# A change to a kernel

A Trainium2 kernel in Tile for eight cores. Each change is traced through the code before it is run; then its result is given, and at the end why.

## The inputs

From the reference program:

~~~python
kernel_name = 'mk_adj_resnorm_d1_adj_r2_c1aaba'
~~~

The reference program's inputs, by name, type and shape, before any split over the cores:

~~~text
x: bfloat16 [32, 256, 64]
adj: bfloat16 [32, 256, 256]
L0_gnn_W_pre: bfloat16 [128, 64]
L0_gnn_b_pre: bfloat16 [64]
L0_gnn_W_post: bfloat16 [832, 64]
L0_gnn_b_post: bfloat16 [64]
~~~

## The kernel

This version passes the check below. Lines that stand in the diff are not repeated here, as marked.

~~~python
import numpy as np
import ml_dtypes
from concourse import mybir
ALU = mybir.AluOpType
ACT = mybir.ActivationFunctionType
AX = mybir.AxisListType
BF = mybir.dt.bfloat16
F32 = mybir.dt.float32
I16 = mybir.dt.int16
U16 = mybir.dt.uint16
U32 = mybir.dt.uint32
G, N, D = 4, 256, 64
BS, NQ, NJ = 13, 5, 4
NB = NQ * NJ
SW = 80
KEXP = 19
F0 = 25
LEAD = 1.0625
CS = 2.0 ** -8 * (1 - 2.0 ** -7)
C0 = 32768.0 + 9.0
# ... lines 21 to 28 stand in the diff
        "adj": (("core_a", "core_b", "hbm"), None, None),
    }
def kernel(tc, ins, outs):
    nc = tc.nc
    x, adj = ins["x"], ins["adj"]
    wpre, bpre = ins["L0_gnn_W_pre"], ins["L0_gnn_b_pre"]
    wpost, bpost = ins["L0_gnn_W_post"], ins["L0_gnn_b_post"]
    out = outs[0]
    cb = np.zeros((128, 256 + 64), np.float32)
    cb[:, 0:256] = np.repeat(BS - 1 - np.arange(64) // NQ, NJ)[None, :]
    ic = np.eye(64) - 1.0 / 64
    for h in range(2):
        cb[64 * h:64 * h + 64, 256:] = ic
    cbt = nc.inline_tensor(cb.astype(ml_dtypes.bfloat16), name="cb")
    idt = nc.inline_tensor(np.eye(128, dtype=ml_dtypes.bfloat16), name="idt")
    sel = np.zeros((128, 2, 128), np.float32)
    for g2 in range(2):
        for j in range(128):
            sel[g2 * 64 + j % 64, g2, j] = 1.0 if j < 64 else -1.0
    selt = nc.inline_tensor(sel.reshape(128, 256), name="sel")
    ET = mybir.EngineType
    with (
        tc.tile_pool(name="sb", bufs=1) as sb,
        tc.tile_pool(name="wk", bufs=2) as wk,
        tc.psum_pool(name="ps", bufs=2) as psp,
        tc.psum_pool(name="sp", bufs=3) as spp,
        tc.manual_schedule(engines={ET.PE, ET.Activation, ET.DVE, ET.Pool}),
    ):
        def ps(shape, dtype=F32):
            return psp.tile(shape, dtype, name="ps", tag="ps", uniquify=True)
        def ps2(shape, dtype=F32):
            return spp.tile(shape, dtype, name="S", tag="S", uniquify=True)
        def tile(name, shape, dtype=BF):
            return sb.tile(shape, dtype, name=name)
        gp = nc.gpsimd
        xs = tile("xs", [128, 2, G, D])
        xv = x[:, :, :].rearrange("g (t p) c -> t p g c", t=2)
        nc.sync.dma_start(out=xs[:, 0], in_=xv[0])
        nc.scalar.dma_start(out=xs[:, 1], in_=xv[1])
        ident_ = tile("ident", [128, 128])
        nc.sync.dma_start(out=ident_[:], in_=idt[:, :])
        ident = ident_[:]
        wp2 = tile("wp2", [128, 2, D])
        nc.sync.dma_start(out=wp2[:, 0], in_=wpre[:, :])
        nc.sync.dma_start(out=wp2[0:64, 1], in_=wpre[64:128, :])
        cs = tile("cs", [128, cb.shape[1]])
        nc.sync.dma_start(out=cs[:], in_=cbt[:, :])
        nc.sync.dma_start(out=wp2[64:128, 1], in_=wpre[0:64, :])
        As = tile("As", [128, G, 2, N])
        for pr in range(2):
            nc.sync.dma_start(out=As[:, 2 * pr:2 * pr + 2].rearrange("p g t m -> p (g t) m"),
                              in_=adj[2 * pr:2 * pr + 2, :, :].rearrange("g (t p) m -> p (g t) m", t=2))
        w1p_ = [wp2[0:64, 0], wp2[64:128, 1]]
        w2p_ = [wp2[0:64, 1], wp2[64:128, 0]]
        rconst, icp = cs[:, 0:256], cs[:, 256:]
        wview = wpost[64:832, :].rearrange("(s p) c -> p s c", s=3)
        wab = tile("wab", [128, 6, D])
        nc.sync.dma_start(out=wab[:, 0:3], in_=wview[64:192])
        nc.sync.dma_start(out=wab[0:64, 3:6], in_=wview[0:64])
        nc.sync.dma_start(out=wab[64:128, 3:6], in_=wview[192:256])
        wz = tile("wz", [128, 512])
        nc.vector.memset(wz[:].bitcast(U32), 0)
        epsc = tile("epsc", [128, 1], F32)
        nc.vector.memset(epsc[:], EPS)
        warm = tile("warm", [128, 1], F32)
        nc.scalar.activation(out=warm[:], in_=epsc[:], func=ACT.Ln, bias=1.0)
        wm = ps([128, 512])
        def spin():
            nc.tensor.matmul(wm[:], lhsT=wz[:, 0:128], rhs=wz[:], start=True, stop=True)
        for i in range(6):
            spin()
        A1 = tile("A1", [128, G, 2, NJ, 2, SW])
        W = tile("W", [128, 2, 2, NJ, 2, SW])
        V6 = tile("V6", [128, 2, 64, NJ])
        VS = tile("VS", [128, 2, G, 128])
        xT = tile("xT", [128, 2, N])
        XB = tile("XB", [128, 2, 4, 2, 64])
        bd1 = tile("bd1", [128, 128])
        bd2 = tile("bd2", [128, 128])
        nid = tile("nid", [128, 128])
        bpr = tile("bpr", [128, 2, D])
        brow = tile("brow", [128, 192])
        wl = tile("wl", [64, 5, D], F32)
        ones = tile("ones", [128, 128])
        sgn = tile("sgn", [128, 1], F32)
        nc.vector.memset(bpr[:].rearrange("k a b -> k (a b)").bitcast(U32), 0)
        nc.vector.memset(bd1[:].bitcast(U32), 0)
        nc.vector.memset(bd2[:].bitcast(U32), 0)
        nc.vector.memset(A1[:].rearrange("p g t j c w -> p (g t j c) w")[:, :, 64:].bitcast(U32), 0)
        nc.vector.memset(W[:].rearrange("p a d j c w -> p (a d j c) w")[:, :, 64:].bitcast(U32), 0)
        nc.vector.memset(XB[:].rearrange("k a t g p -> k (a t g p)").bitcast(U32), 0)
        nc.vector.memset(brow[:].bitcast(U32), 0)
        nc.vector.memset(wl[:], 0.0)
        nc.vector.memset(ones[:], 1.0)
        nc.vector.memset(sgn[0:64], -BIG)
        nc.vector.memset(sgn[64:128], BIG)
        for h in range(2):
            gp.dma_start(out=bpr[0:1, h], in_=bpre[:].rearrange("(o d) -> o d", o=1))
        w3 = tile("w3", [64, 3, 3, D])
        for st in range(3):
            gp.dma_start(out=w3[:, st], in_=wview[64 * st:64 * st + 64])
        wx = tile("wx", [64, D])
        gp.dma_start(out=wx[:], in_=wpost[0:64, :])
        bpo = tile("bpo", [1, D])
        gp.dma_start(out=bpo[:], in_=bpost[:].rearrange("(o d) -> o d", o=1))
        bpc = tile("bpc", [64, 1])
        gp.dma_start(out=bpc[:], in_=bpre[:].rearrange("(d o) -> d o", o=1))
        sels = tile("sels", [128, 2, 128], F32)
        gp.dma_start(out=sels[:], in_=selt[:, :].rearrange("p (a b) -> p a b", a=2))
        lo, hi = slice(0, 64), slice(64, 128)
        nc.scalar.activation(out=bd2[hi, hi], in_=w2p_[1], func=ACT.Copy)
        nc.scalar.activation(out=bd1[lo, lo], in_=w1p_[0], func=ACT.Copy)
        nc.scalar.activation(out=nid[:], in_=ident, func=ACT.Copy, scale=-1.0)
        pt = ps([128, 2, 2, 128], BF)
        for pr in range(2):
            for t in range(2):
                nc.tensor.transpose(pt[:, pr, t, :], xs[:, t, 2 * pr:2 * pr + 2, :], ident)
# ... lines 146 to 165 stand in the diff
                nc.tensor.matmul(vn[:, kt, pr, :], lhsT=xT[:, pr, kt * 128:kt * 128 + 128], rhs=bd2[:], start=True, stop=True)
# ... lines 167 to 172 stand in the diff
        mab = tile("mab", [128, 2], F32)
        mq = tile("mq", [128, 2, 2], F32)
        rsc = tile("rsc", [128, 2, 2], F32)
        for s_ in range(1, BS):
            w_ = 256 - s_ * NB
            e = wk.tile([128, 2, w_], BF, name="cmp%d" % s_, tag="cmp", bufs=12)
# ... lines 179 to 301 stand in the diff
                for t in range(2):
                    nc.tensor.matmul(up[:, pr, t, :], lhsT=ones[:], rhs=bpr[:].rearrange("k g d -> k (g d)"), start=True, stop=False)
                    nc.tensor.matmul(up[:, pr, t, :], lhsT=xT[:, pr, t * 128:t * 128 + 128], rhs=bd1[:], start=False, stop=True)
            nc.scalar.activation(out=UU[:, :, :, 0], in_=up[:], func=ACT.Copy, scale=-1.0)
            gp.tensor_tensor(out=UU[:, :, :, 1], in0=UU[:, :, :, 0], in1=UU[:, :, :, 0], op=ALU.mult)
        dg = tile("dg", [128, 2, 2, 4], F32)
        rdg = tile("rdg", [128, 2, 4], F32)
        pe_ = tile("pe_", [128, 2, 4], F32)
# ... lines 310 to 316 stand in the diff
                for k in range(4):
                    for kt in range(2):
                        nc.tensor.matmul(dgp[:, 0, pr, k:k + 1], lhsT=AT[:, kt, 2 * pr + k // 2, (k % 2) * 128:(k % 2) * 128 + 128],
                                         rhs=ones[:, 0:1], start=(kt == 0), stop=(kt == 1))
                for k in range(4):
                    for kt in range(2):
# ... lines 323 to 343 stand in the diff
        MST = tile("MST", [128, 2, 2 * N])
        sq = tile("sq", [128, 2, 4, D], F32)
        vr0 = tile("vr0", [128, 2, 4, D], F32)
        sts = {}
        def st_mm(pr):
            st = sts[pr] = ps([128, 4, 128])
            for k in range(4):
# ... lines 351 to 378 stand in the diff
        wc = tile("wc", [128, 192])
# ... lines 380 to 584 stand in the diff
~~~

## The check

Each version is built for the chip and then run in the instruction-level simulator with its race detector on. The run must end, and the outputs must be finite and agree with the reference within bounds. A version can fail by a data race, a semaphore race, a deadlock, NaN or inf, wrong values, a read of memory that it has not written, or a refusal by the build. The simulator fills memory that was never written with NaN and refuses most reads of bytes that still belong to an earlier tile. Tile gives a tile its slot at its first write; tiles of one tag take their slots in the order in which the code first writes them, while other ready work may be reordered; a deadlock over slots is found when the kernel is built.

## Change 1, to the kernel above

~~~diff
--- before.py
+++ after.py
@@ -21,8 +21,6 @@
 BIG = 1.0e9
 AVG = 4.86
 EPS = 1e-5
-WARM = 6
-DIRECT = ()
 def input_shard_spec():
     return {
         "x": (("core_a", "core_b", "hbm"), None, None),
@@ -146,20 +144,14 @@
         spin()
         nc.vector.tensor_copy(out=xT[:].bitcast(U32), in_=pt[:].rearrange("k r t p -> k r (t p)").bitcast(U32))
         nc.scalar.activation(out=bd2[lo, lo], in_=w2p_[0], func=ACT.Copy)
-        vps = ps2([128, 2, 512])
-        vv = vps[:, :, 0:256].rearrange("k a (j m) -> k a j m", j=NJ)
+        vps = [ps2([128, 512]) for _ in range(2)]
+        vv = [v_[:, 0:256].rearrange("k (j m) -> k j m", j=NJ) for v_ in vps]
         for pr in range(2):
             for g2 in range(2):
                 r = slice(64 * g2, 64 * g2 + 64)
-                nc.tensor.matmul(vps[r, pr, 0:256], lhsT=w2p_[g2], rhs=xT[r, pr, :], start=True, stop=True)
-        nc.vector.tensor_copy(out=V6[:, 0], in_=vv[:, 0].rearrange("k j m -> k m j"))
-        nc.scalar.activation(out=V6[:, 1], in_=vv[:, 1].rearrange("k j m -> k m j"), func=ACT.Copy)
-        nc.scalar.activation(out=bd1[hi, hi], in_=w1p_[1], func=ACT.Copy)
-        AM = tile("AM", [128, G * NQ, N])
-        def build_a1(g, eng):
-            src = As[:, g].rearrange("p t (j w) -> p (t j) w", j=NJ).unsqueeze(2).to_broadcast([128, 2 * NJ, 2, 64])
-            eng.tensor_scalar(out=A1[:, g].rearrange("p t j c w -> p (t j) c w")[:, :, :, 0:64], in0=src,
-                              scalar1=0.0, scalar2=LEAD, op0=ALU.is_gt, op1=ALU.mult)
+                nc.tensor.matmul(vps[pr][r, 0:256], lhsT=w2p_[g2], rhs=xT[r, pr, :], start=True, stop=True)
+        nc.vector.tensor_copy(out=V6[:, 0], in_=vv[0].rearrange("k j m -> k m j"))
+        nc.scalar.activation(out=V6[:, 1], in_=vv[1].rearrange("k j m -> k m j"), func=ACT.Copy)
         vn = ps([128, 2, 2, 128])
         for kt in range(2):
             for pr in range(2):
@@ -167,6 +159,36 @@
         vnv = vn[:].rearrange("m k r (g d) -> m k (r g) d", g=2)
         nc.scalar.activation(out=VS[:, :, :, 0:64], in_=vnv, func=ACT.Copy)
         nc.scalar.activation(out=VS[:, :, :, 64:128], in_=vnv, func=ACT.Square)
+        nc.scalar.activation(out=bd1[hi, hi], in_=w1p_[1], func=ACT.Copy)
+        AM = tile("AM", [128, G * NQ, N])
+        AT = tile("AT", [128, 2, G, N])
+        aps = {}
+        def build_a1(g, eng):
+            src = As[:, g].rearrange("p t (j w) -> p (t j) w", j=NJ).unsqueeze(2).to_broadcast([128, 2 * NJ, 2, 64])
+            eng.tensor_scalar(out=A1[:, g].rearrange("p t j c w -> p (t j) c w")[:, :, :, 0:64], in0=src,
+                              scalar1=0.0, scalar2=LEAD, op0=ALU.is_gt, op1=ALU.mult)
+        def copy(eng, dst, src):
+            if eng == "v":
+                nc.vector.tensor_copy(out=dst.bitcast(U32), in_=src.bitcast(U32))
+            else:
+                nc.scalar.activation(out=dst, in_=src, func=ACT.Copy)
+        def at_mm(h):
+            aps[h] = ps([128, 2, 2, 2, 128], BF)
+            for g in range(2):
+                for kt in range(2):
+                    for t in range(2):
+                        nc.tensor.transpose(aps[h][:, kt, g, t, :], As[:, 2 * h + g, t, kt * 128:kt * 128 + 128], ident)
+        def at_evac(h, eng):
+            copy(eng, AT[:, :, 2 * h:2 * h + 2, :].rearrange("k a g n -> k a (g n)"), aps[h][:].rearrange("k a g t p -> k a (g t p)"))
+        def am_mm(t_, u0, u1):
+            for u in range(u0, u1):
+                pr_, k_ = divmod(u, 2 * NQ)
+                kt, g2 = divmod(k_, 2)
+                for t in range(2):
+                    src = A1[:, 2 * pr_ + g2, t].rearrange("p j c w -> p (j c w)").rearrange("p (k q) -> p q k", q=NQ)[:, kt]
+                    nc.tensor.transpose(t_[:, u - u0, t, :], src, ident)
+        def am_evac(t_, u0, u1, eng):
+            copy(eng, AM[:, u0:u1].rearrange("k u n -> k (u n)"), t_.rearrange("k u t p -> k (u t p)"))
         rk = ps([128, 2, 256])
         nc.tensor.matmul(rk[:], lhsT=ident, rhs=rconst.unsqueeze(1).to_broadcast([128, 2, 256]), start=True, stop=False)
         V8 = V6[:].rearrange("k a m j -> k a (m j)")
@@ -179,123 +201,112 @@
             nc.vector.tensor_tensor(out=e[:], in0=V8[:, :, s_ * NB:], in1=V8[:, :, 0:w_], op=ALU.is_ge)
             nc.tensor.matmul(rk[:, :, s_ * NB:], lhsT=ident, rhs=e[:], start=False, stop=False)
             nc.tensor.matmul(rk[:, :, 0:w_], lhsT=nid[:], rhs=e[:], start=False, stop=(s_ == BS - 1))
-            if s_ == 5:
+            if s_ == 4:
+                at_mm(0)
+                at_evac(0, "s")
+            if s_ in (5, 6):
+                nc.vector.tensor_reduce(out=mab[:, s_ - 5:s_ - 4], in_=vps[s_ - 5][:, 0:256], axis=AX.X, op=ALU.max, apply_absolute_value=True)
+            if s_ == 7:
+                nc.vector.tensor_scalar(out=mab[:], in0=mab[:], scalar1=1e-30, scalar2=LEAD / CS, op0=ALU.max, op1=ALU.mult)
+            if s_ == 8:
                 build_a1(0, nc.vector)
-            if s_ == 8:
-                build_a1(1, nc.vector)
-        nc.vector.tensor_reduce(out=mab[:], in_=vps[:, :, 0:256], axis=AX.X, op=ALU.max, apply_absolute_value=True)
-        nc.vector.tensor_scalar(out=mab[:], in0=mab[:], scalar1=1e-30, scalar2=LEAD / CS, op0=ALU.max, op1=ALU.mult)
-        nc.vector.tensor_scalar(out=mq[:, 0], in0=mab[:], scalar1=LEAD, scalar2=None, op0=ALU.mult)
-        nc.vector.tensor_scalar(out=mq[:, 1], in0=mab[:], scalar1=-LEAD, scalar2=None, op0=ALU.mult)
-        nc.vector.reciprocal(out=rsc[:], in_=mq[:])
-        def am_mm(t_, u0, u1):
-            for u in range(u0, u1):
-                pr_, k_ = divmod(u, 2 * NQ)
-                kt, g2 = divmod(k_, 2)
-                for t in range(2):
-                    src = A1[:, 2 * pr_ + g2, t].rearrange("p j c w -> p (j c w)").rearrange("p (k q) -> p q k", q=NQ)[:, kt]
-                    nc.tensor.transpose(t_[:, u - u0, t, :], src, ident)
-        def am_evac(t_, u0, u1, eng):
-            src, dst = t_.rearrange("k u t p -> k (u t p)"), AM[:, u0:u1].rearrange("k u n -> k (u n)")
-            if eng == "v":
-                nc.vector.tensor_copy(out=dst.bitcast(U32), in_=src.bitcast(U32))
-            else:
-                nc.scalar.activation(out=dst, in_=src, func=ACT.Copy)
-        am0 = ps2([128, 8, 2, 128], BF)
-        am_mm(am0[:, 0:4], 0, 4)
-        am_mm(am0[:, 4:8], 4, 8)
+            if s_ == 9:
+                nc.vector.tensor_scalar(out=mq[:, 0], in0=mab[:], scalar1=LEAD, scalar2=None, op0=ALU.mult)
+                nc.vector.tensor_scalar(out=mq[:, 1], in0=mab[:], scalar1=-LEAD, scalar2=None, op0=ALU.mult)
+            if s_ == 11:
+                nc.vector.reciprocal(out=rsc[:], in_=mq[:])
+        build_a1(1, nc.vector)
         step = float(KEXP * 128)
         top = float((F0 + KEXP * (BS - 1)) * 128)
         bot = float(F0 * 128)
         wt = tile("wt", [128, 2, NQ, 2, 2, D])
-        wpss = {}
-        def lead(pr, d, eng):
+        def lead(pr, d):
             rin = rk[:, pr].rearrange("k (m j) -> k j m", j=NJ)
-            o, sc, bi = W[:, pr, d, :, 0, 0:64].bitcast(I16), (step, -step)[d], (bot + 8, top + 8)[d]
-            if eng == "v":
-                nc.vector.tensor_scalar(out=o, in0=rin, scalar1=sc, scalar2=bi, op0=ALU.mult, op1=ALU.add)
-            else:
-                nc.scalar.activation(out=o, in_=rin, func=ACT.Copy, scale=sc, bias=bi)
+            nc.scalar.activation(out=W[:, pr, d, :, 0, 0:64].bitcast(I16), in_=rin, func=ACT.Copy,
+                                 scale=(step, -step)[d], bias=(bot + 8, top + 8)[d])
         def value(pr, d):
             nc.vector.scalar_tensor_tensor(
-                out=W[:, pr, d, :, 1, 0:64], in0=W[:, pr, d, :, 0, 0:64], scalar=rsc[:, d, pr:pr + 1], in1=vv[:, pr],
+                out=W[:, pr, d, :, 1, 0:64], in0=W[:, pr, d, :, 0, 0:64], scalar=rsc[:, d, pr:pr + 1], in1=vv[pr],
                 op0=ALU.mult, op1=ALU.mult)
-        def wt_mm(pr):
-            wpss[pr] = ps2([128, NQ, 2, 2, D], BF)
-            for kt in range(NQ):
+        def wt_mm(t_, pr, k0, k1):
+            for kt in range(k0, k1):
                 for d in range(2):
                     src = W[:, pr, d].rearrange("p j c w -> p (j c w)").rearrange("p (k q) -> p q k", q=NQ)[:, kt]
-                    nc.tensor.transpose(wpss[pr][:, kt, :, d, :], src, ident)
-        def wt_evac(pr, k0, k1, eng):
-            src, dst = wpss[pr][:, k0:k1], wt[:, pr, k0:k1]
-            if eng == "v":
-                nc.vector.tensor_copy(out=dst.rearrange("k q g d c -> k (q g d c)").bitcast(U32), in_=src.rearrange("k q g d c -> k (q g d c)").bitcast(U32))
+                    nc.tensor.transpose(t_[:, kt - k0, :, d, :], src, ident)
+        def wt_evac(t_, pr, k0, k1, eng):
+            copy(eng, wt[:, pr, k0:k1].rearrange("k q g d c -> k (q g d c)"), t_.rearrange("k q g d c -> k (q g d c)"))
+        fin, Ss, accs = {}, {}, {}
+        H2 = 2 * N
+        def group(c):
+            return (0, c, 10) if c < 10 else (1, c - 10, 6) if c < 16 else (2, c - 16, 6)
+        def cm(c):
+            grp, ch, _ = group(c)
+            h = grp - 1
+            full = grp == 0 or ch < 4
+            jh = ch % 2 if grp == 0 or not full else ch // 2
+            kts = (ch // 2,) if grp == 0 else (2 * (ch % 2), 2 * (ch % 2) + 1) if full else (4,)
+            if c == 21:
+                S = Ss[c] = [ps2([128, 512]) for _ in range(2)]
+                banks = [t_[:, 0:256] for t_ in S]
             else:
-                nc.scalar.activation(out=dst, in_=src, func=ACT.Copy)
-        lead(0, 0, "s")
-        lead(0, 1, "s")
-        value(0, 0)
-        value(0, 1)
-        wt_mm(0)
-        am_evac(am0[:, 0:4], 0, 4, "s")
-        lead(1, 0, "s")
-        lead(1, 1, "s")
-        am_evac(am0[:, 4:8], 4, 8, "v")
-        wt_evac(0, 0, 2, "v")
-        wt_evac(0, 2, 4, "s")
-        wt_evac(0, 4, 5, "v")
-        value(1, 0)
-        value(1, 1)
-        fin, Ss, accs = {}, {}, {}
-        def cm(c):
-            pr, ch = divmod(c, 2 * NQ)
-            kt, jh = ch // 2, ch % 2
-            S = Ss[c] = ps2([128, 2, 2, N])
-            for g2 in range(2):
-                for jj in range(2):
-                    j = 2 * jh + jj
-                    r = slice(32 * j, 32 * j + 32)
-                    nc.tensor.matmul(S[:, jj, g2, :], lhsT=wt[r, pr, kt, g2].rearrange("k d c -> k (d c)"),
-                                     rhs=AM[r, pr * 2 * NQ + kt * 2 + g2, :], start=True, stop=True,
-                                     tile_position=(32 * j, 0))
+                S = ps2([128, 2, 512])
+                Ss[c] = S[:] if full else S[:, :, 0:256]
+                banks = [S[:, jj] for jj in range(2)]
+            for i, kt in enumerate(kts):
+                for g2 in range(2):
+                    for jj in range(2):
+                        j = 2 * jh + jj
+                        r = slice(32 * j, 32 * j + 32)
+                        am, o = AM[r, (grp > 0) * 10 + kt * 2 + g2, :], banks[jj]
+                        if grp == 0:
+                            o = o[:, 256 * g2:256 * g2 + 256]
+                        else:
+                            am = am.rearrange("k (f t) -> k f t", t=4)[:, :, 2 * h:2 * h + 2]
+                            o = o[:, 256 * i + 128 * g2:256 * i + 128 * g2 + 128]
+                        nc.tensor.matmul(o, lhsT=wt[r, int(grp > 0), kt, g2].rearrange("k d c -> k (d c)"), rhs=am,
+                                         start=True, stop=True, tile_position=(32 * j, 0))
         def acc_tile(w_=4 * N):
             return wk.tile([128, w_], U16, name="acc%d" % w_, tag="acc%d" % w_, bufs=6)
-        def low(c):
-            return Ss[c][:].rearrange("p r g n -> p (r g n)").bitcast(U16).rearrange("p (f two) -> p f two", two=2)[:, :, 0]
+        def low(t_):
+            if len(t_.shape) == 2:
+                return t_.bitcast(U16).rearrange("p (f two) -> p f two", two=2)[:, :, 0]
+            return t_.bitcast(U16).rearrange("p b (f two) -> p b f two", two=2)[:, :, :, 0]
+        def vmax(w_, in0, in1):
+            na = acc_tile(w_)
+            nc.vector.tensor_tensor(out=na[:], in0=in0, in1=in1, op=ALU.max)
+            return na
+        def evacuate(w_, src):
+            a = acc_tile(w_)
+            nc.scalar.activation(out=a[:] if len(src.shape) == 2 else a[:].rearrange("p (b f) -> p b f", b=2), in_=low(src), func=ACT.Copy)
+            return a
         def ev(c):
-            if c % 10 == 9:
-                a = accs[c] = acc_tile(2 * N)
-                nc.scalar.activation(out=a[:], in_=low(c)[:, 2 * N:], func=ACT.Copy)
+            if c == 21:
+                accs[c] = evacuate(N, Ss[c][1][:, 0:256])
             else:
-                a = accs[c] = acc_tile()
-                nc.scalar.activation(out=a[:], in_=low(c), func=ACT.Copy)
+                accs[c] = evacuate(4 * N if Ss[c].shape[-1] == 512 else H2, Ss[c])
         def mg(c):
-            pr, ch = divmod(c, 2 * NQ)
+            grp, ch, n_ = group(c)
+            f = fin.get(grp)
             if ch == 0:
-                fin[pr] = accs[c]
-            elif ch < 9:
-                na = acc_tile()
-                nc.vector.tensor_tensor(out=na[:], in0=accs[c][:], in1=fin[pr][:], op=ALU.max)
-                fin[pr] = na
-            if ch == 8:
-                pre = acc_tile(2 * N)
-                nc.vector.tensor_tensor(out=pre[:], in0=fin[pr][:, 0:2 * N], in1=fin[pr][:, 2 * N:], op=ALU.max)
-                fin[pr] = pre
-            if ch == 9:
-                b, na = acc_tile(2 * N), acc_tile(2 * N)
-                nc.vector.tensor_tensor(out=b[:], in0=low(c)[:, 0:2 * N], in1=fin[pr][:], op=ALU.max)
-                nc.vector.tensor_tensor(out=na[:], in0=b[:], in1=accs[c][:], op=ALU.max)
-                fin[pr] = na
-        AT = tile("AT", [128, 2, G, N])
-        aps = {}
-        def at_mm(g):
-            aps[g] = ps([128, 2, 2, 128], BF)
-            for kt in range(2):
-                for t in range(2):
-                    nc.tensor.transpose(aps[g][:, kt, t, :], As[:, g, t, kt * 128:kt * 128 + 128], ident)
-        def at_evac(g):
-            nc.vector.tensor_copy(out=AT[:, :, g, :].bitcast(U32), in_=aps[g][:].rearrange("k a t p -> k a (t p)").bitcast(U32))
+                f = accs[c]
+            elif c == 21:
+                f = vmax(N, vmax(N, low(Ss[c][0][:, 0:256]), f[:])[:], accs[c][:])
+            elif accs[c].shape[-1] == 4 * N:
+                f = vmax(4 * N, accs[c][:], f[:])
+            else:
+                f = vmax(H2, accs[c][:], f[:])
+            if grp == 0 and ch == 9:
+                f = vmax(H2, f[:, 0:H2], f[:, H2:])
+            if grp and ch == 3:
+                v4 = f[:].rearrange("p (b i w) -> p b i w", b=2, i=2)
+                na = acc_tile(H2)
+                nc.vector.tensor_tensor(out=na[:].rearrange("p (b w) -> p b w", b=2), in0=v4[:, :, 0], in1=v4[:, :, 1], op=ALU.max)
+                f = na
+            if c in (15, 20):
+                f = vmax(N, f[:, 0:N], f[:, N:])
+            fin[grp] = f
         UU = tile("UU", [128, 2, 2, 2, 128])
+        US = tile("US", [128, 2, 2, 2, 2, 64])
         def u_mm():
             up = ps([128, 2, 2, 128])
             for pr in range(2):
@@ -310,7 +321,6 @@
         ld = tile("ld", [128, 2, 4], F32)
         amp = tile("amp", [128, 2, 4], F32)
         att = tile("att", [128, 2, 4], F32)
-        dia = tile("dia", [128, 2, 4, 128])
         def degrees():
             dgp = ps([128, 2, 2, 4])
             for pr in range(2):
@@ -323,21 +333,22 @@
                         nc.tensor.matmul(dgp[:, 1, pr, k:k + 1],
                                          lhsT=AT[:, kt, 2 * pr:2 * pr + 2, :].rearrange("k g n -> k (g n)").rearrange("k (p t) -> k t p", t=4)[:, k],
                                          rhs=ones[:, 0:1], start=(kt == 0), stop=(kt == 1))
+            return dgp
+        def degrees2(dgp):
             nc.vector.tensor_copy(out=dg[:], in_=dgp[:])
             gp.tensor_scalar(out=pe_[:], in0=dg[:, 0], scalar1=-1.0, scalar2=1.0, op0=ALU.mult, op1=ALU.add)
             gp.tensor_scalar(out=pe_[:], in0=pe_[:], scalar1=0.0, scalar2=None, op0=ALU.max)
+            for pr in range(2):
+                for g2 in range(2):
+                    for t in range(2):
+                        gp.tensor_scalar(out=US[:, pr, g2, t], in0=UU[:, pr, t, :, 64 * g2:64 * g2 + 64], scalar1=pe_[:, pr, 2 * g2 + t:2 * g2 + t + 1], scalar2=None, op0=ALU.mult)
+            nc.scalar.activation(out=ld[:], in_=dg[:, 1], func=ACT.Ln, bias=1.0)
             nc.vector.tensor_scalar(out=rdg[:], in0=dg[:, 0], scalar1=1.0, scalar2=None, op0=ALU.max)
+        def logs2():
             nc.vector.reciprocal(out=rdg[:], in_=rdg[:])
-            for pr in range(2):
-                for k in range(4):
-                    gp.tensor_scalar(out=dia[:, pr, k], in0=ident, scalar1=pe_[:, pr, k:k + 1], scalar2=None, op0=ALU.mult)
-        def logs():
-            nc.scalar.activation(out=ld[:], in_=dg[:, 1], func=ACT.Ln, bias=1.0)
-            warm2 = tile("warm2", [128, 1], F32)
-            nc.scalar.activation(out=warm2[:], in_=ld[:, 0, 0:1], func=ACT.Sqrt, scale=0.0)
-        def logs2():
             nc.vector.tensor_scalar(out=amp[:], in0=ld[:], scalar1=1.0 / AVG, scalar2=None, op0=ALU.mult)
             nc.vector.tensor_scalar(out=att[:], in0=ld[:], scalar1=EPS, scalar2=1.0 / AVG, op0=ALU.max, op1=ALU.mult)
+        def logs3():
             nc.vector.reciprocal(out=att[:], in_=att[:])
         PQ = tile("PQ", [128, 2, 4, 128], F32)
         MS = tile("MS", [128, 2, 4, 128])
@@ -351,28 +362,28 @@
                 g2, t = k // 2, k % 2
                 for kt in range(2):
                     nc.tensor.matmul(st[:, k, :], lhsT=AT[:, kt, 2 * pr + g2, t * 128:t * 128 + 128], rhs=VS[:, kt, 2 * pr + g2], start=(kt == 0), stop=False)
-                nc.tensor.matmul(st[:, k, :], lhsT=dia[:, pr, k], rhs=UU[:, pr, t, :, 64 * g2:64 * g2 + 64], start=False, stop=True)
+                nc.tensor.matmul(st[:, k, :], lhsT=ident, rhs=US[:, pr, g2, t].rearrange("p a d -> p (a d)"), start=False, stop=True)
         def st_pq(pr):
             nc.vector.tensor_tensor(out=PQ[:, pr], in0=sts[pr][:], in1=rdg[:, pr].unsqueeze(2).to_broadcast([128, 4, 128]), op=ALU.mult)
             P, Q = PQ[:, pr, :, 0:64], PQ[:, pr, :, 64:128]
             gp.tensor_tensor(out=sq[:, pr], in0=P, in1=P, op=ALU.mult)
             gp.tensor_tensor(out=vr0[:, pr], in0=Q, in1=sq[:, pr], op=ALU.subtract)
-            gp.tensor_scalar(out=vr0[:, pr], in0=vr0[:, pr], scalar1=0.0, scalar2=None, op0=ALU.max)
             gp.tensor_copy(out=MS[:, pr, :, 0:64], in_=P)
         def st_sqrt(pr):
-            nc.scalar.activation(out=MS[:, pr, :, 64:128], in_=vr0[:, pr], func=ACT.Sqrt, bias=epsc[:])
+            gp.tensor_scalar(out=vr0[:, pr], in0=vr0[:, pr], scalar1=0.0, scalar2=EPS, op0=ALU.max, op1=ALU.add)
+            gp.tensor_scalar(out=MS[:, pr, :, 64:128], in0=vr0[:, pr], scalar1=0.5, scalar2=None, op0=ALU.pow)
         def st_tr(pr):
             mp = sts[pr] = ps([128, 4, 128], BF)
             for k in range(4):
                 nc.tensor.transpose(mp[:, k, :], MS[:, pr, k, :], ident)
-        def st_out(pr):
-            nc.vector.tensor_copy(out=MST[:, pr].bitcast(U32), in_=sts[pr][:].rearrange("k a p -> k (a p)").bitcast(U32))
+        def st_out(pr, eng):
+            copy(eng, MST[:, pr], sts[pr][:].rearrange("k a p -> k (a p)"))
         cen = {}
-        def center(t, F_, P_, name):
+        def center(t, F_, P_, name, eng):
             sm = tile(name + "m", [P_, F_], F32)
             nc.vector.tensor_reduce(out=sm[:], in_=t, axis=AX.X, op=ALU.add)
             o = cen[name] = tile(name + "f", [P_, F_, D])
-            nc.vector.scalar_tensor_tensor(out=o[:], in0=sm[:].unsqueeze(2).to_broadcast([P_, F_, D]), scalar=-1.0 / 64, in1=t, op0=ALU.mult, op1=ALU.add)
+            eng.scalar_tensor_tensor(out=o[:], in0=sm[:].unsqueeze(2).to_broadcast([P_, F_, D]), scalar=-1.0 / 64, in1=t, op0=ALU.mult, op1=ALU.add)
         wae = tile("wae", [128, 192])
         w1T = tile("w1T", [64, 128])
         id2 = tile("id2", [64, 2, 64])
@@ -380,205 +391,238 @@
         dsc = tile("dsc", [128, 2, 2], F32)
         def flat(a):
             return a.rearrange("k s c -> k (s c)")
+        w1s = {}
         def weights1():
-            w1t = ps([64, 2, 64], BF)
+            w1t = w1s[0] = ps([64, 2, 64], BF)
             for h in range(2):
                 nc.tensor.transpose(w1t[:, h, :], w1p_[0], ident[0:64, 0:64])
-            nc.vector.tensor_copy(out=w1T[:], in_=w1t[:].rearrange("k h d -> k (h d)"))
-            dsp = ps([128, 2, 2])
+            dsp = w1s[1] = ps([128, 2, 2])
             for h in range(2):
                 nc.tensor.matmul(dsp[:, h, :], lhsT=sels[:, h, :], rhs=mab[:], start=True, stop=True)
-            nc.vector.tensor_scalar(out=dsc[:], in0=dsp[:], scalar1=2.0 ** -23 / LEAD, scalar2=None, op0=ALU.mult)
+        def weights1b():
+            nc.scalar.activation(out=w1T[:], in_=w1s[0][:].rearrange("k h d -> k (h d)"), func=ACT.Copy)
+            nc.scalar.activation(out=dsc[:], in_=w1s[1][:], func=ACT.Copy, scale=2.0 ** -23 / LEAD)
         def weights2():
             wsc = flat(cen["wl"][:, 0:3])
-            wcp = ps([128, 192])
+            wcp = w1s[2] = ps([128, 192])
             nc.tensor.matmul(wcp[:], lhsT=w1T[:], rhs=wsc, start=True, stop=False)
             nc.tensor.matmul(wcp[:, 0:64], lhsT=id2[:].rearrange("k a b -> k (a b)"), rhs=cen["wl"][:, 3], start=False, stop=True)
-            bp_ = ps([1, 192])
+            bp_ = w1s[3] = ps([1, 192])
             nc.tensor.matmul(bp_[:], lhsT=bpc[:], rhs=wsc, start=True, stop=False)
             nc.tensor.matmul(bp_[:, 0:64], lhsT=ones[0:64, 0:1], rhs=cen["wl"][:, 4], start=False, stop=True)
-            nc.vector.tensor_copy(out=wc[:], in_=wcp[:])
-            nc.scalar.activation(out=brow[0:1], in_=bp_[:], func=ACT.Copy)
+        def weights2b():
+            nc.scalar.activation(out=wc[:], in_=w1s[2][:], func=ACT.Copy)
+            nc.scalar.activation(out=brow[0:1], in_=w1s[3][:], func=ACT.Copy)
         O = [tile("O%d" % pr, [128, 4 * D]) for pr in range(2)]
-        every = [tile("ev%d" % pr, [128, 8, 4 * D]) for pr in range(2)]
-        ems, dms, Gps = {}, {}, {}
-        def decode(pr):
-            M = fin[pr]
-            dm = dms[pr] = wk.tile([128, 2, N], BF, name="dm", tag="dm")
-            em = ems[pr] = wk.tile([128, 2 * N], BF, name="em", tag="em")
+        every = [tile("ev%d" % k, [128, 8, (4, 2, 2)[k] * D]) for k in range(3)]
+        Os = [O[0][:], O[1][:, 0:2 * D], O[1][:, 2 * D:]]
+        ems, dms, Gps, Ys, Zs, vrs = {}, {}, {}, {}, {}, {}
+        pair_of, t_of = (0, 1, 1), ((0, 1, 2, 3), (0, 1), (2, 3))
+        def decode(k):
+            M, nt = fin[k], len(t_of[k])
+            n_ = 64 * nt
+            dm = dms[k] = wk.tile([128, 2 * n_], BF, name="dm%d" % k, tag="dm%d" % k, bufs=1)
+            em = ems[k] = wk.tile([128, 2 * n_], BF, name="em%d" % k, tag="em%d" % k, bufs=1)
             for g2 in range(2):
-                nc.vector.tensor_scalar(out=dm[:, g2], in0=M[:, g2 * N:g2 * N + N], scalar1=-C0, scalar2=dsc[:, g2, pr:pr + 1], op0=ALU.add, op1=ALU.mult)
+                nc.vector.tensor_scalar(out=dm[:, g2 * n_:g2 * n_ + n_], in0=M[:, g2 * n_:g2 * n_ + n_], scalar1=-C0,
+                                        scalar2=dsc[:, g2, pair_of[k]:pair_of[k] + 1], op0=ALU.add, op1=ALU.mult)
             nc.vector.tensor_scalar(out=em[:], in0=M[:], scalar1=0.0, scalar2=None, op0=ALU.is_equal)
-        def by4(a):
-            return a.rearrange("k (f t) -> k t f", t=4)
-        def go(pr, t):
-            return Gps[pr][:, t // 2, (t % 2) * 192:(t % 2) * 192 + 192]
-        def proj1(pr):
-            Gp = Gps[pr] = ps2([128, 2, 512])
-            for h in range(2):
-                nc.tensor.matmul(Gp[:, h, 0:384], lhsT=ones[:], rhs=brow[:].unsqueeze(1).to_broadcast([128, 2, 192]), start=True, stop=False)
-            for t in range(4):
-                nc.tensor.matmul(go(pr, t), lhsT=by4(MST[:, pr])[:, t], rhs=flat(cen["wab"][:, 3:6]), start=False, stop=False)
-            for t in range(4):
+        def by(a, nt):
+            return a.rearrange("k (f t) -> k t f", t=nt)
+        def gh(k):
+            return range(len(t_of[k]) // 2)
+        def go(k, i):
+            return Gps[k][:, 512 * (i // 2) + (i % 2) * 192:512 * (i // 2) + (i % 2) * 192 + 192]
+        def proj1(k):
+            pr, ts = pair_of[k], t_of[k]
+            Gps[k] = ps2([128, 1024]) if k == 0 else ps([128, 512])
+            for h in gh(k):
+                nc.tensor.matmul(Gps[k][:, 512 * h:512 * h + 384], lhsT=ones[:], rhs=brow[:].unsqueeze(1).to_broadcast([128, 2, 192]), start=True, stop=False)
+            for i, t in enumerate(ts):
+                nc.tensor.matmul(go(k, i), lhsT=by(MST[:, pr], 4)[:, t], rhs=flat(cen["wab"][:, 3:6]), start=False, stop=False)
+            for i, t in enumerate(ts):
                 xl = XB[:, pr, t].rearrange("k g p -> k (g p)")
-                nc.tensor.matmul(go(pr, t), lhsT=xl, rhs=wc[:], start=False, stop=False)
-                nc.tensor.matmul(go(pr, t)[:, 0:64], lhsT=xl, rhs=icp, start=False, stop=False)
-        def proj2(pr):
-            d4 = by4(dms[pr][:].rearrange("k g n -> k (g n)"))
-            e4 = by4(ems[pr][:])
-            for t in range(4):
-                nc.tensor.matmul(go(pr, t), lhsT=d4[:, t], rhs=flat(cen["wab"][:, 0:3]), start=False, stop=False)
-            for t in range(4):
-                nc.tensor.matmul(go(pr, t), lhsT=e4[:, t], rhs=wae[:], start=False, stop=(t % 2 == 1))
-        Ys = {}
-        def norm1(pr):
-            Gv = Gps[pr][:, :, 0:384].rearrange("p h (t s c) -> p h t s c", t=2, s=3)
-            Y = wk.tile([128, 2, 2, D], F32, name="Y", tag="Y")
-            Y2 = wk.tile([128, 2, 2, D], F32, name="Y2", tag="Y2")
-            Ys[pr] = Y, Y2
+                nc.tensor.matmul(go(k, i), lhsT=xl, rhs=wc[:], start=False, stop=False)
+                nc.tensor.matmul(go(k, i)[:, 0:64], lhsT=xl, rhs=icp, start=False, stop=False)
+        def proj2(k):
+            nt = len(t_of[k])
+            for i in range(nt):
+                nc.tensor.matmul(go(k, i), lhsT=by(dms[k][:], nt)[:, i], rhs=flat(cen["wab"][:, 0:3]), start=False, stop=False)
+            for i in range(nt):
+                nc.tensor.matmul(go(k, i), lhsT=by(ems[k][:], nt)[:, i], rhs=wae[:], start=False, stop=(i % 2 == 1))
+        def norm1(k):
+            pr, ts = pair_of[k], t_of[k]
+            nt, nh = len(ts), len(gh(k))
+            Gv = Gps[k][:].rearrange("p (h w) -> p h w", h=nh)[:, :, 0:384].rearrange("p h (t s c) -> p h t s c", t=2, s=3)
+            Y = Ys[k] = wk.tile([128, nh, 2, D], F32, name="Y%d" % k, tag="Y%d" % k, bufs=1)
+            Z = Zs[k] = wk.tile([128, nh, 2, D], F32, name="Z%d" % k, tag="Z%d" % k, bufs=1)
             def bc(a):
-                return a[:, pr].rearrange("p (h t) -> p h t", h=2).unsqueeze(3).to_broadcast([128, 2, 2, D])
+                return a[:, pr, ts[0]:ts[0] + nt].rearrange("p (h t) -> p h t", h=nh).unsqueeze(3).to_broadcast([128, nh, 2, D])
             nc.vector.tensor_tensor(out=Y[:], in0=Gv[:, :, :, 1, :], in1=bc(amp), op=ALU.mult)
-            nc.vector.tensor_tensor(out=Y2[:], in0=Gv[:, :, :, 2, :], in1=bc(att), op=ALU.mult)
+            nc.vector.tensor_tensor(out=Z[:], in0=Gv[:, :, :, 2, :], in1=bc(att), op=ALU.mult)
             nc.vector.tensor_tensor(out=Y[:], in0=Gv[:, :, :, 0, :], in1=Y[:], op=ALU.add)
-            nc.vector.tensor_tensor(out=Y[:], in0=Y[:], in1=Y2[:], op=ALU.add)
-        sds = {}
-        def norm2(pr):
-            Y, Y2 = Ys[pr]
-            nc.scalar.activation(out=Y2[:], in_=Y[:], func=ACT.Square)
-        def norm3(pr):
-            Y, Y2 = Ys[pr]
-            vr = sds[pr] = wk.tile([128, 4], F32, name="vr", tag="vr")
-            nc.vector.tensor_reduce(out=vr[:], in_=Y2[:].rearrange("p h t c -> p (h t) c"), axis=AX.X, op=ALU.add)
-        def norm4(pr):
-            sd = wk.tile([128, 4], F32, name="sd", tag="sd")
-            nc.scalar.activation(out=sd[:], in_=sds[pr][:], func=ACT.Sqrt, bias=epsc[:], scale=1.0 / 64)
-            sds[pr] = sd
-        def norm5(pr):
-            Y, sd = Ys[pr][0], sds[pr]
-            nc.vector.reciprocal(out=sd[:], in_=sd[:])
+        def norm2(k):
+            Y, Z, nt = Ys[k], Zs[k], len(t_of[k])
+            nc.vector.tensor_tensor(out=Y[:], in0=Y[:], in1=Z[:], op=ALU.add)
+            vr = vrs[k] = wk.tile([128, nt], F32, name="vr%d" % k, tag="vr%d" % k, bufs=1)
+            for i in range(nt):
+                y, z = Y[:, i // 2, i % 2], Z[:, i // 2, i % 2]
+                nc.vector.scalar_tensor_tensor(out=z, in0=y, scalar=1.0 / 64, in1=y, op0=ALU.mult, op1=ALU.mult, accum_out=vr[:, i:i + 1])
+        def norm3(k):
+            Y, nt = Ys[k], len(t_of[k])
+            rs = wk.tile([128, nt], F32, name="rs%d" % k, tag="rs%d" % k, bufs=1)
+            gp.tensor_scalar(out=rs[:], in0=vrs[k][:], scalar1=EPS, scalar2=-0.5, op0=ALU.add, op1=ALU.pow)
             nc.vector.tensor_tensor(
-                out=O[pr][:].rearrange("p (t c) -> p t c", c=D), in0=Y[:].rearrange("p h t c -> p (h t) c"),
-                in1=sd[:].unsqueeze(2).to_broadcast([128, 4, D]), op=ALU.mult)
-        def store(pr, parts, sem):
-            ov = out[:, :, :].rearrange("(r a g) (p t) c -> a (g p) r (t c)", a=2, g=2, t=4)[pr]
+                out=Os[k].rearrange("p (t c) -> p t c", c=D), in0=Y[:].rearrange("p h t c -> p (h t) c"),
+                in1=rs[:].unsqueeze(2).to_broadcast([128, nt, D]), op=ALU.mult)
+        def send(k, parts):
             for i, p_ in enumerate(parts):
-                cc.remote_dma_broadcast_einops(every[pr][p_], O[pr][p_], remote_sem=cc.sems[sem + i], repeat="R p f -> S p R f")
+                cc.remote_dma_broadcast_einops(every[k][p_], Os[k][p_], remote_sem=cc.sems[k + i], repeat="R p f -> S p R f")
+        def store(k, parts):
+            ov = out[:, :, :].rearrange("(r a g) (p t) c -> a (g p) r (t c)", a=2, g=2, t=4)[pair_of[k]]
+            ov = ov[:, :, t_of[k][0] * D:(t_of[k][-1] + 1) * D]
             for i, p_ in enumerate(parts):
-                cc.wait_inc(cc.sems[sem + i], 16, acquire=[every[pr][p_]])
-                if len(parts) == 1:
-                    for h in range(2):
-                        nc.sync.dma_start(out=ov[:, 4 * h:4 * h + 4], in_=every[pr][:, 4 * h:4 * h + 4])
-                else:
-                    nc.sync.dma_start(out=ov[p_], in_=every[pr][p_])
+                cc.wait_inc(cc.sems[k + i], 16, acquire=[every[k][p_]])
+                nc.sync.dma_start(out=ov[p_], in_=every[k][p_])
         gp.tensor_tensor(out=wl[:, 0:3], in0=w3[:, 0], in1=w3[:, 1], op=ALU.add)
         gp.tensor_tensor(out=wl[:, 0:3], in0=wl[:, 0:3], in1=w3[:, 2], op=ALU.add)
         gp.tensor_copy(out=wl[:, 3], in_=wx[:])
         gp.tensor_copy(out=wl[0:1, 4], in_=bpo[:])
+        build_a1(2, gp)
+        front = ps2([128, 2, 1024], BF)
+        am0, wt0 = front[:, 0].rearrange("k (u t p) -> k u t p", u=4, t=2), front[:, 1, 0:256].rearrange("k (q g d c) -> k q g d c", q=1, g=2, d=2)
+        am_mm(am0, 0, 4)
+        lead(0, 0)
+        lead(0, 1)
+        am_evac(am0, 0, 4, "s")
+        value(0, 0)
+        value(0, 1)
+        wt_mm(wt0, 0, 0, 1)
+        wt_evac(wt0, 0, 0, 1, "v")
+        wtr = ps([128, 4, 2, 2, D], BF)
+        wt_mm(wtr[:], 0, 1, 5)
+        cm(0)
+        wt_evac(wtr[:], 0, 1, 5, "v")
+        lead(1, 0)
+        lead(1, 1)
+        cm(1)
+        am1 = ps([128, 4, 2, 128], BF)
+        am_mm(am1[:], 4, 8)
+        value(1, 0)
+        am_evac(am1[:], 4, 8, "v")
+        value(1, 1)
         for h in range(2):
             r = slice(64 * h, 64 * h + 64)
             gp.tensor_copy(out=XB[r, :, :, h, :], in_=xT[r].rearrange("k a (p t) -> k a t p", t=4))
-        build_a1(2, gp)
-        build_a1(3, gp)
         gp.tensor_copy(out=id2[:], in_=ident[0:64, 0:64].unsqueeze(1).to_broadcast([64, 2, 64]))
-        with tc.collective(replica_groups=[list(range(8))], shared_outs=[e[:] for e in every], sems=3) as cc:
-            am1 = ps([128, 2, 2, 128], BF)
-            cm(0)
-            cm(1)
-            am_mm(am1[:], 8, 10)
-            wt_mm(1)
+        with tc.collective(replica_groups=[list(range(8))], shared_outs=[e[:] for e in every], sems=4) as cc:
             ev(0); mg(0)
-            am_evac(am1[:], 8, 10, "v")
-            wt_evac(1, 0, 3, "v")
-            wt_evac(1, 3, 5, "v")
+            build_a1(3, nc.vector)
             u_mm()
-            center(wab[:], 6, 128, "wab")
             cm(2)
-            at_mm(0)
             ev(1); mg(1)
-            at_evac(0)
+            am2 = ps([128, 2, 2, 128], BF)
+            am_mm(am2[:], 8, 10)
+            cm(3)
+            am_evac(am2[:], 8, 10, "v")
+            center(wab[:], 6, 128, "wab", nc.vector)
+            ev(2); mg(2)
             at_mm(1)
-            cm(3)
-            ev(2); mg(2)
-            at_evac(1)
-            at_mm(2)
             cm(4)
+            at_evac(1, "v")
             ev(3); mg(3)
-            at_evac(2)
-            at_mm(3)
+            wta = ps([128, 4, 2, 2, D], BF)
+            wt_mm(wta[:], 1, 0, 4)
             cm(5)
+            wt_evac(wta[:], 1, 0, 4, "v")
             ev(4); mg(4)
-            at_evac(3)
-            degrees()
+            dgp = degrees()
             cm(6)
+            degrees2(dgp)
             ev(5); mg(5)
-            logs()
+            am3 = ps([128, 4, 2, 128], BF)
+            am_mm(am3[:], 10, 14)
+            cm(7)
+            logs2()
+            am_evac(am3[:], 10, 14, "v")
+            ev(6); mg(6)
+            am4 = ps([128, 4, 2, 128], BF)
+            am_mm(am4[:], 14, 18)
+            cm(8)
+            logs3()
+            am_evac(am4[:], 14, 18, "s")
+            center(wl[:], 5, 64, "wl", nc.vector)
             gp.tensor_scalar(out=wae[:], in0=flat(cen["wab"][:, 0:3]), scalar1=sgn[:], scalar2=None, op0=ALU.mult)
-            am2 = ps([128, 4, 2, 128], BF)
-            am_mm(am2[:], 10, 14)
-            cm(7)
-            ev(6); mg(6)
-            am_evac(am2[:], 10, 14, "v")
-            am3 = ps([128, 4, 2, 128], BF)
-            am_mm(am3[:], 14, 18)
-            cm(8)
             ev(7); mg(7)
-            am_evac(am3[:], 14, 18, "s")
-            am4 = ps([128, 2, 2, 128], BF)
-            am_mm(am4[:], 18, 20)
+            weights1()
             cm(9)
+            weights1b()
             ev(8); mg(8)
-            am_evac(am4[:], 18, 20, "v")
-            logs2()
             st_mm(0)
             cm(10)
+            st_pq(0)
             ev(9); mg(9)
-            st_pq(0)
-            center(wl[:], 5, 64, "wl")
-            st_mm(1)
+            am5 = ps([128, 1024], BF)
+            am5a = am5[:, 0:512].rearrange("k (u t p) -> k u t p", u=2, t=2)
+            am5w = am5[:, 512:768].rearrange("k (q g d c) -> k q g d c", q=1, g=2, d=2)
+            am_mm(am5a, 18, 20)
+            wt_mm(am5w, 1, 4, 5)
             cm(11)
+            am_evac(am5a, 18, 20, "v")
+            wt_evac(am5w, 1, 4, 5, "v")
             ev(10); mg(10)
-            st_pq(1)
-            weights1()
             weights2()
             cm(12)
+            weights2b()
+            decode(0)
             ev(11); mg(11)
             st_sqrt(0)
+            st_mm(1)
             st_tr(0)
             cm(13)
+            st_out(0, "s")
+            st_pq(1)
             ev(12); mg(12)
-            st_out(0)
-            decode(0)
             proj1(0)
             proj2(0)
             cm(14)
             ev(13); mg(13)
             norm1(0)
-            st_sqrt(1)
-            st_tr(1)
             cm(15)
             ev(14); mg(14)
             norm2(0)
-            st_out(1)
             cm(16)
             ev(15); mg(15)
+            st_sqrt(1)
             norm3(0)
-            norm4(0)
+            send(0, [slice(0, 128)])
+            store(0, [slice(0, 128)])
+            st_tr(1)
             cm(17)
+            decode(1)
             ev(16); mg(16)
-            norm5(0)
-            store(0, [slice(0, 128)], 0)
+            st_out(1, "s")
             cm(18)
             ev(17); mg(17)
+            proj1(1)
+            proj2(1)
             cm(19)
             ev(18); mg(18)
-            proj1(1)
+            norm1(1)
+            cm(20)
+            norm2(1)
             ev(19); mg(19)
-            decode(1)
-            proj2(1)
-            norm1(1)
-            norm2(1)
+            proj1(2)
+            cm(21)
             norm3(1)
-            norm4(1)
-            norm5(1)
-            store(1, [slice(0, 64), slice(64, 128)], 1)
+            send(1, [slice(0, 128)])
+            store(1, [slice(0, 128)])
+            ev(20); mg(20)
+            ev(21); mg(21)
+            decode(2)
+            proj2(2)
+            norm1(2)
+            norm2(2)
+            norm3(2)
+            send(2, [slice(0, 64), slice(64, 128)])
+            store(2, [slice(0, 64), slice(64, 128)])
~~~

### Trace

1. The hunks, in order.
 - Header: `WARM` and `DIRECT` go.
 - Front: `vps` becomes two `S` tiles `[128, 512]`. `bd1[hi, hi]` moves down. `AT`, `at_mm(h)` and `am_mm` move up and `copy` is added; `aps[h]` now covers two graphs.
 - Rank loop: `at_mm(0)` at `s_ == 4`, and the `mab`, `mq`, `rsc` work is spread over s_ = 5 to 11.
 - `cm`/`ev`/`mg`: 22 chunks in three groups, tags `acc1024`, `acc512`, `acc256`; chunk 21 takes two `S` tiles.
 - Degrees: `dia` is replaced by `US`; Ln moves; the reciprocals are split off.
 - `st_sqrt` and `norm3` use `ALU.pow` on Pool instead of Sqrt on ScalarE; `norm2` uses `accum_out`.
 - Decode, projection, norm and store are indexed by k = 0, 1, 2; `sems=4`; three `every` tiles.
 - The order of calls is rewritten.

2. PSUM space. `ps` has 2 buffers of one bank and `S` has 3 of 4 KiB, so 2 + 6 = 8 banks, the full 16 KiB per partition. `aps[h]`, `wtr`, `am1`, `wta`, `am3` and `am4` hold 1024 bf16 = 2 KiB each; `am5` is 2 KiB; `front` is 2 × 1024 bf16 = 4 KiB; `Gps[0]` is 4 KiB and `Gps[1]`, `Gps[2]` are 2 KiB. All fit.

3. `S` slots at the front. vps0, vps1 and `front` fill the three. Can `cm(0)` and `cm(1)` be written? vps0's last reader is `value(0, 1)`, ahead of `wt_mm(wt0...)` in dataflow. `front` is last read by `am_evac(am0, 0, 4, "s")` and `wt_evac(wt0, 0, 0, 1, "v")`, both coded before `cm(1)`. vps1 is last read by `value(1, 1)`, coded after `am_evac(am1[:], 4, 8, "v")`, whose transposes follow `cm(1)` on PE. If `cm(1)` had to take vps1's slot, there would be a cycle: `cm(1)` on `value(1, 1)`, that behind `am_evac(am1)` on VectorE, that on `am_mm(am1)` behind `cm(1)`. Slots come from a free pool, so S0 takes vps0's and S1 takes `front`'s. `cm(2)` then takes vps1's, freed by `value(1, 1)`, or S0's, freed by `ev(0)`. No cycle under that rule; a strict rotation would break it.

4. `ps` slots at the front. `rk` is held until `lead(1, 1)`. `aps[0]` takes the other slot once `vn` is read by the two VS activations, which precede `at_evac(0, "s")` on ScalarE. `wtr` follows `aps[0]`. `am1` needs `wtr` or `rk` gone; `wt_evac(wtr...)` and the leads are coded before it. `up` and `am2` follow freed tiles likewise.

5. `ps` slots in the middle and at the end. `weights1` needs both slots: `am3` and `am4` are evacuated before it. `st_mm(0)` follows `weights1b()`. `weights2` needs both: `st_pq(0)` and the am5 evacuations precede it. `st_mm(1)` and `st_tr(0)` need both: `weights2b()` precedes. `Gps[1]` and `Gps[2]` can hold both slots together; `st_out(1, "s")` has freed the last transpose, `st_out(0, "s")` the one before, and `st_pq(1)` the tile of `st_mm(1)`. Closed.

6. `S` slots at the end. At `cm(21)` S20 is live, S19 is read by `ev(19); mg(19)` coded earlier, and S18 by `ev(18)`. Two free slots for two tiles. `Gps[0]` sits beside S13 and S14; `norm1(0)` frees it before `cm(15)` or `cm(16)` needs it, and `ev(13)` frees S13. Closed.

7. `cm` indices. c = 0: kt 0, jh 0, AM rows 0 and 1, wt kt 0, written by the evacuations of `am0` and `wt0`. c = 4: kt 2, rows 4 and 5, from `am1`. c = 8: rows 8 and 9, from `am2`. c = 10: group 1, ch 0, kts (0, 1), rows 10 to 13 from `am3`, wt from `wta`. c = 11: kts (2, 3), rows 14 to 17 from `am4`. c = 14: kt 4, rows 18 and 19 and wt kt 4 from `am5`, evacuated after `cm(11)`. c = 21: ch 5, jh 1, kt 4. Groups 1 and 2 cover j 0 to 3 with kt 0 to 4 exactly once. In every chunk the two row tiles jj write different banks, so the skill's row-tile collision in one bank (PSUM page) does not arise.

8. Widths in `mg`. Group 0: ten 1024-wide merges, then halves to 512. Group 1: ch 0 to 3 are 1024, the `v4` maximum over i gives (b, w) 512, ch 4 and 5 are 512, and c = 15 halves to 256. Group 2: c = 20 halves to 256, and c = 21 merges 256-wide `low(Ss[c][0][:, 0:256])` and `accs[c]`. Columns are g2·128 + 2f + t', which `by(..., 2)` undoes. `S[:, :, 0:256]` reads only written columns: i = 0 and g2 give 0 to 255. `acc256` has five tiles in six buffers. `fin[0]` occupies one `acc512` buffer until `decode(0)`. Closed.

9. Does `am5` let PE write a bank VectorE reads? Both transposes sets are issued before either evacuation, and Tile orders same-bank pairs within a tile. Nothing accumulates there, so a transpose clearing the bits does no harm.

10. `US`. `out=US[:, pr, g2, t]` is `[128, 2, 64]`, as is `UU[:, pr, t, :, 64 * g2:64 * g2 + 64]`, with column 2·g2 + t of `pe_`. `ident` times it equals the old diagonal times UU; with 0/1 degrees of the clamp no extra rounding matters. `u_mm` writes UU before `degrees2`. All operands are in SBUF, legal for Pool. `AT` is complete: `at_evac(0, "s")` and `at_evac(1, "v")` precede `degrees()`.

11. Roots. `st_sqrt` computes max(vr0, 0) + EPS, then power 0.5, so the base is positive. `norm3` computes (vr + EPS) to -0.5, with vr a sum of squares over 64. Neither can give NaN. Is `pow` legal on Pool? The Trainium skill does not say; the operands are SBUF. Does `accum_out` add? The skill describes an accumulator output without fixing the reduction for `scalar_tensor_tensor`. Read as a sum, it replaces the old Square and `tensor_reduce`. This stays an uncertainty.

12. `mab`. s_ = 5 and 6 write columns 0 and 1 from `vps[0]`, `vps[1]`; s_ = 7 scales; 9 fills `mq`; 11 inverts to `rsc`; `value` reads `rsc` later. `dsc` is written in `weights1b()` before `decode(0)`. `wc`, `brow` and `cen["wl"]` precede `proj1(0)`.

13. Collective. `sems[k + i]` uses 0, 1, 2, 3, one per transfer, each waited once with 16 on its own `every` slice. `send(1)` reads O[1] columns 0 to 127 while `norm3(2)` writes 128 to 255, which are disjoint. Every core sends before it waits, so a blocked queue cannot form a cycle across cores. `ov` slices t·64, matching `t_of`; k = 1 and 2 write disjoint output columns.

14. Weighing. No fault follows from the printed lines. The riskiest access is the write of `cm(1)` into the `S` tag while vps1 is live; it is closed by `wt_evac(wt0, 0, 0, 1, "v")` and `am_evac(am0, 0, 4, "s")`, which free `front`. Next come `pow` on Pool and the meaning of `accum_out`. The forecast is a pass.

Verdict before the run: it passes the check (chance of passing: 75 in 100).

### Result

The version was refused by the build.

~~~text
AssertionError: tensor_scalar on nc.gpsimd: op0=pow and op1=bypass must each be one of bypass, add, subtract, mult, max, min, is_equal, is_gt, is_ge, is_le, is_lt, the Pool engine's TENSOR_SCALAR op set (neuron-cc: NCC_IXCG966 "Instruction engine check failed (Pool)"; a bit-vector op pair is a Vector-engine-only form there, NCC_IBIR766). not_equal and the bit-vector ops run on nc.vector.tensor_scalar; divide, pow, mod and abs_max on neither engine's tensor_scalar
~~~

## Trying a fix

The message refuses a `tensor_scalar` on `nc.gpsimd` with `op0=pow` and `op1=bypass`. That pair is the second line of `st_sqrt`, which raises `vr0[:, pr]` to 0.5 with `op0=ALU.pow` and no second operation. The change put it in place of a ScalarE `Sqrt`. Step 11 asked whether `pow` is legal on Pool, and step 14 still forecast a pass. `norm3` has the same slip as `op1=ALU.pow` with -0.5, so it would be refused next. The message rules out `pow` in `tensor_scalar` on VectorE too, so changing engine is no cure. This repair supplies both roots otherwise: ScalarE `Sqrt` for 0.5, and `Sqrt` followed by VectorE `reciprocal` for -0.5. The Pool clamp with `max` and `add` is allowed and stays.

~~~diff
--- before.py
+++ after.py
@@ -372,5 +372,5 @@
         def st_sqrt(pr):
             gp.tensor_scalar(out=vr0[:, pr], in0=vr0[:, pr], scalar1=0.0, scalar2=EPS, op0=ALU.max, op1=ALU.add)
-            gp.tensor_scalar(out=MS[:, pr, :, 64:128], in0=vr0[:, pr], scalar1=0.5, scalar2=None, op0=ALU.pow)
+            nc.scalar.activation(out=MS[:, pr, :, 64:128], in_=vr0[:, pr], func=ACT.Sqrt)
         def st_tr(pr):
             mp = sts[pr] = ps([128, 4, 128], BF)
@@ -472,5 +472,6 @@
             Y, nt = Ys[k], len(t_of[k])
             rs = wk.tile([128, nt], F32, name="rs%d" % k, tag="rs%d" % k, bufs=1)
-            gp.tensor_scalar(out=rs[:], in0=vrs[k][:], scalar1=EPS, scalar2=-0.5, op0=ALU.add, op1=ALU.pow)
+            nc.scalar.activation(out=rs[:], in_=vrs[k][:], func=ACT.Sqrt, bias=epsc[:])
+            nc.vector.reciprocal(out=rs[:], in_=rs[:])
             nc.vector.tensor_tensor(
                 out=Os[k].rearrange("p (t c) -> p t c", c=D), in0=Y[:].rearrange("p h t c -> p (h t) c"),
~~~

No `pow` remains in the printed lines. `vr0` already holds its EPS, and `norm3` gets it from `epsc`, with the division by 64 done in `norm2`. No tile is added. Each new ScalarE or VectorE instruction waits only for work coded earlier, so the manual order gains no cycle. The build stopped early, so a second fault may be hidden: the sum expected from `accum_out`, or a slot wait around `cm(1)` or `cm(21)`. A pass is still more likely. Chance of passing: 77 in 100.

The patched version passed the check.

The run confirms that replacing both `pow` lines clears the refusal, and that no second fault was hidden: the slot waits and the sum from `accum_out` hold in the simulator. The patched version was not run on a chip. The patch cures the fault. It gives up moving the two roots off ScalarE; the rest of the change stays. No run tested either hunk alone.

## Why change 1 failed

The rule comes from the message: a Pool `tensor_scalar` takes its operations from a fixed set, and `pow` is allowed in `tensor_scalar` on neither Pool nor VectorE. Before the change nothing broke it. Both roots were `ACT.Sqrt` activations on ScalarE, with a VectorE `reciprocal` after the second, and the printed Pool `tensor_scalar` lines used only `mult`, `add`, `max` and `is_gt`.

On a chip. The build refuses this version, so no program exists and nothing reaches a chip.

The trace in hindsight. Step 11 asked the deciding question and then let it go with "the operands are SBUF". That checks the memory, not the operation. The earlier code gave no example of a power on Pool, so a new operation on this engine was visible; the message states the set itself. Its other doubt, whether `accum_out` adds, was settled by the pass of the patched version.

Step 8 miscounts group 0 with "ten 1024-wide merges": chunk 0 only sets `fin[0]` to its evacuated tile, so ten chunks make nine merges. The slip has no bearing on the refusal. The patched version keeps the slot schedule of steps 3 to 6.

To carry over. When a change moves a function to another engine's `tensor_scalar`, check each ALU op, `op0` and `op1` separately, against that engine's op set for that instruction; legal operand memory does not settle it.
